# A change to a kernel

A Trainium2 kernel in raw Bass. Each change is traced through the code before it is run; then its result is given, and at the end why.

## The inputs

From the reference program:

~~~python
kernel_name = 'mk_seq_postln_d1_jaxref_r8_f9eae1'
_drawn_inputs = setup_inputs
def setup_inputs(seed: int=0):
    np.random.seed(seed)
    _w = jnp.asarray
    def _L0_attn_setup():
        import jax, jax.numpy as jnp
        import numpy as np
        import math
        B, S, HID = (2, 500, 128)
        H, W, STRIDE = (16, 64, 32)
        D = HID // H
        key = jax.random.key(seed)
        ks = jax.random.split(key, 10)
        std = 0.02
        inp = {'hidden_states': jax.random.normal(ks[0], (B, S, HID), dtype=jnp.float32), 'Wq': jax.random.normal(ks[1], (HID, HID), dtype=jnp.float32) * std, 'bq': jnp.zeros((HID,), dtype=jnp.float32), 'Wk': jax.random.normal(ks[2], (HID, HID), dtype=jnp.float32) * std, 'bk': jnp.zeros((HID,), dtype=jnp.float32), 'Wv': jax.random.normal(ks[3], (HID, HID), dtype=jnp.float32) * std, 'bv': jnp.zeros((HID,), dtype=jnp.float32), 'Wo': jax.random.normal(ks[4], (HID, HID), dtype=jnp.float32) * std, 'bo': jnp.zeros((HID,), dtype=jnp.float32), 'pos_bias': jax.random.normal(ks[5], (H, W, W), dtype=jnp.float32) * std}
        return inp
    _L0_attn_in = _L0_attn_setup()
    def _L0_ffn_setup():
        import jax, jax.numpy as jnp
        import numpy as np
        TOP_K = 2
        key = jax.random.key(seed)
        k0, k1, k2, k3, k4 = jax.random.split(key, 5)
        B, S, D, H, E = (4, 256, 128, 256, 8)
        x = jax.random.normal(k0, (B, S, D), dtype=jnp.float32)
        router_w = jax.random.normal(k1, (E, D), dtype=jnp.float32) * D ** (-0.5)
        w_gate = jax.random.normal(k2, (E, D, H), dtype=jnp.float32) * D ** (-0.5)
        w_up = jax.random.normal(k3, (E, D, H), dtype=jnp.float32) * D ** (-0.5)
        w_down = jax.random.normal(k4, (E, H, D), dtype=jnp.float32) * H ** (-0.5)
        return {'x': x, 'router_w': router_w, 'w_gate': w_gate, 'w_up': w_up, 'w_down': w_down}
    _L0_ffn_in = _L0_ffn_setup()
    _d = {'L0_attn_hidden_states': _L0_attn_in['hidden_states'], 'L0_attn_Wq': _L0_attn_in['Wq'], 'L0_attn_bq': _L0_attn_in['bq'], 'L0_attn_Wk': _L0_attn_in['Wk'], 'L0_attn_bk': _L0_attn_in['bk'], 'L0_attn_Wv': _L0_attn_in['Wv'], 'L0_attn_bv': _L0_attn_in['bv'], 'L0_attn_Wo': _L0_attn_in['Wo'], 'L0_attn_bo': _L0_attn_in['bo'], 'L0_attn_pos_bias': _L0_attn_in['pos_bias'], 'L0_ffn_router_w': _L0_ffn_in['router_w'], 'L0_ffn_w_gate': _L0_ffn_in['w_gate'], 'L0_ffn_w_up': _L0_ffn_in['w_up'], 'L0_ffn_w_down': _L0_ffn_in['w_down']}
    _x0 = _d['L0_attn_hidden_states']
    _d['L0_attn_hidden_states'] = jax.random.normal(jax.random.fold_in(jax.random.key(seed), 1), (32, 256, 128), dtype=_x0.dtype)
    del _x0
    return _d
def setup_inputs(seed=0):
    import zlib
    import numpy as np
    out = dict(_drawn_inputs(seed))
    spreads = {'L0_attn_bq': (0.0, 0.8),
     'L0_attn_bk': (0.0, 2.0),
     'L0_attn_bv': (0.0, 0.1),
     'L0_attn_bo': (0.0, 0.1)}
    factors = {'L0_attn_Wq': 7.716, 'L0_attn_Wk': 7.525, 'L0_attn_pos_bias': 26.638}
    for name, (base, spread) in spreads.items():
        noise = np.random.default_rng([zlib.crc32(name.encode()), seed]).standard_normal(out[name].shape)
        drawn = base * np.exp(spread * noise) if base else spread * noise
        out[name] = jnp.asarray(drawn.astype(out[name].dtype))
    for name, factor in factors.items():
        out[name] = (out[name] * factor).astype(out[name].dtype)
    return out
~~~

## The kernel

This version passes the check below. Parts that the changes do not touch are left out, as marked.

~~~python
from contextlib import ExitStack
import math
import concourse.bass as bass
from concourse import mybir
F32 = mybir.dt.float32
F32R = mybir.dt.float32r
F16 = mybir.dt.float16
BF16 = mybir.dt.bfloat16
U32 = mybir.dt.uint32
I32 = mybir.dt.int32
ALU = mybir.AluOpType
ACT = mybir.ActivationFunctionType
AX_X = mybir.AxisListType.X
P = 128
B, S, DM = 32, 256, 128
# ... lines 16 to 47 left out
NU = len(UNITS)
# ... lines 49 to 55 left out
def build(nc, x, wq, bq, wk, bk, wv, bv, wo, bo, bias, bias_t, rw_t, wg, wu, wd, out):
# ... lines 57 to 62 left out
    with ExitStack() as ctx:
        def sb(name, shape, dt=F32):
            return ctx.enter_context(nc.sbuf_tensor(name, shape, dt))
        def sem(name):
            return ctx.enter_context(nc.semaphore(name))
        bank = [ctx.enter_context(nc.psum_tensor(f"bank{i}", [P, 512], F32)) for i in range(2)]
        score_ps = ctx.enter_context(nc.psum_tensor("score_ps", [P, 2, 512], F32))
        scoret_ps = ctx.enter_context(nc.psum_tensor("scoret_ps", [P, 2, 512], F32))
# ... lines 71 to 74 left out
        fold = sb("fold", [P, P], F16)
# ... lines 76 to 81 left out
        bias_hl = sb("bias_hl", [P, 2, 1024], F16)
# ... lines 83 to 93 left out
        def sb(name, shape, dt=F32):
            return attention.enter_context(nc.sbuf_tensor(name, shape, dt))
# ... lines 96 to 128 left out
        def reuse(tile, taken_up, *shape):
            n = math.prod(shape)
            part = tile[:, taken_up[0]:taken_up[0] + n]
            taken_up[0] += n
            return part.rearrange("p (a b) -> p a b", b=shape[1]) if len(shape) == 2 else part
# ... lines 134 to 169 left out
        dve_made = sem("dve_made")
# ... lines 171 to 210 left out
        def there(k):
            return not isinstance(k, int) or k < STEPS
# ... lines 213 to 215 left out
        def store_half(eng, k, par, n):
            eng.wait_ge(halves, 4 * k + 2 * n + 2)
            eng.nop(nofuse=True)
            for c in range(C):
                part = c % 2 if n == 0 else c // 2
                eng.dma_start(scratch[par, n, :, c, :, :].rearrange("j r t -> r j t"),
                              qk_hl[:, n, part, :]).then_inc(scratched, 16)
# ... lines 223 to 237 left out
        with nc.Block() as block:
            @block.sync
            def _(sp):
# ... lines 241 to 257 left out
                for n, src in ((0, bias), (1, bias_t)):
                    for rows in (0, 64):
                        sp.dma_start(prob[rows:rows + 64, n, :], src).then_inc(bias_in, 16)
# ... lines 261 to 292 left out
                def rows(k):
# ... lines 294 to 299 left out
                def step(i, par, first, last):
                    if there(i + 1):
                        stacks_t(i + 1, 1 - par)
                    if there(i + 2):
                        halves_out(i + 2, par)
                    if there(i + 3):
                        load(i + 3, 1 - par)
                    if there(i + 2):
                        landed(i + 2)
                        stacks_s(i + 2, par)
                    if there(i + 1):
                        rows(i + 1)
# ... lines 312 to 321 left out
                rows(0)
# ... lines 323 to 366 left out
            def _(pool):
# ... lines 368 to 380 left out
                link(pool.tensor_copy(fold[:, :], fold_f[:, :]))
# ... lines 382 to 441 left out
                def step(i, par, first, last):
# ... lines 443 to 450 left out
                    if there(i + 2):
# ... lines 452 to 456 left out
                    if there(i + 1):
# ... lines 458 to 517 left out
            def _(act):
# ... lines 519 to 531 left out
                def v_copy(k, par, n):
# ... lines 533 to 535 left out
                    for a in range(2):
                        rows = slice(64 * a, 64 * a + 64)
                        last = act.copy(v_sb[rows, par, u0:u1, :, a, 0:D],
                                        bank[n][rows, 0:(u1 - u0) * P].rearrange("p (u h d) -> p u h d", h=H, d=D))
                    last.then_inc(v_copied, 1)
                def x1_copy(k, par):
                    act.wait_ge(x1t_ps, k + 1)
                    act.copy(x1t_sb[:, :], bank[1 if there(k + 1) else 0][:, :]).then_inc(x1t_ready, 1)
# ... lines 544 to 547 left out
                def step(i, par, first, last):
                    if not first:
                        ctx_copy(i - 1)
                    for u in range(NU):
                        act.wait_ge(st_ready, NU * i + u + 1)
                        after(act, pv_done, NU * i + u - 1)
                        act.activation(prob[:, (par + u) % 2, :], scoret_ps[:, :, :].rearrange("p b c -> p (b c)"),
                                       ACT.Exp).then_inc(exp_done, 1)
                        if u == 0 and there(i + 2):
                            xt_copy(i + 2, par)
                        if u == 1 and there(i + 2):
                            qk_copy(i + 2)
                        if u == 2 and there(i + 1):
# ... lines 561 to 569 left out
                    if there(i + 1):
# ... lines 571 to 586 left out
                def silu(s):
                    act.wait_ge(gate_ps, s + 1)
                    after(act, h_done, s - 1)
                    act.activation(silu_sb[:, s % 2, :], (score_ps, scoret_ps)[s % 2][:, 0, :], ACT.Silu).then_inc(silu_done, 1)
# ... lines 591 to 625 left out
            def _(dve):
# ... lines 627 to 637 left out
                dve.tensor_copy(bias_hl[:, :, :], prob[:, :, :]).then_inc(dve_made, 1)
                dve.wait_ge(dve_made, 1)
                dve.tensor_tensor(bias_hl[64:128, :, :], prob[64:128, :, :], bias_hl[64:128, :, :],
                                  ALU.subtract).then_inc(dve_made, 1)
                clear(1)
                def maximum(k, par, v, ps=score_ps):
                    dve.wait_ge(s_ready, NU * k + v + 1)
                    dve.tensor_reduce(neg_max[:, par, :, v, :], ps[:, :, :].rearrange("p b (h k) -> p b h k", k=W),
# ... lines 646 to 690 left out
                def top_two(k):
                    dve.wait_ge(logit_ps, k + 1)
                    settle(dve)
                    link(dve.tensor_copy(logit[:, :, :], bank[1 if there(k + 1) else 0][:, 0:TT * E].rearrange("p (t e) -> p t e", t=TT)), k, 1)
# ... lines 695 to 739 left out
                def step(i, par, first, last):
                    for u in range(TURNS):
                        if there(i + 1):
# ... lines 743 to 747 left out
                        if u == NU and there(i + 2):
# ... lines 749 to 851 left out
                def hidden(s):
# ... lines 853 to 855 left out
                    dve.tensor_tensor(h_sb[:, s % HBUF, :, :].rearrange("p c t -> p (c t)"), silu_sb[:, s % 2, :],
                                      (score_ps, scoret_ps)[s % 2][:, 1, :], ALU.mult).then_inc(h_done, 1)
# ... lines 858 to 868 left out
                for v in range(NU):
                    maximum(0, 0, v, (score_ps, scoret_ps)[v % 2])
# ... lines 871 to 910 left out
                for s in range(SLOT_CHUNKS - LATE, SLOT_CHUNKS):
                    scale(s)
            @block.tensor
            def _(pe):
                pe.wait_ge(ident_made, 1)
                def turn_x(k, par):
                    pe.wait_ge(x_in, 16 * (k + 1))
                    after(pe, qk_copied, 2 * k)
                    after(pe, v_copied, 2 * (k - 1))
                    for t in range(TT):
                        last = pe.transpose(bank[1][:, t * P:(t + 1) * P], x_sb[:, par, t, :], ident[:, :])
                    last.then_inc(xt_ps, 1)
                def project_qk(k, par):
                    after(pe, maxt_ready, k - 1)
                    after(pe, res_done, k - 2)
                    pe.wait_ge(xt_ready, k + 1)
                    for n, w in enumerate((w_q, w_k)):
                        if k == 0:
                            pe.wait_ge(w_turned, n + 1)
                        pe.matmul(bank[n][:, :], w[:, :], xt_sb[:, par, :], start=True, stop=True).then_inc(qk_ps, 1)
                def turn_x1(k, par):
                    pe.wait_ge(x1_done, k + 1)
                    if there(k + 3):
                        pe.wait_ge(qk_copied, 2 * (k + 4))
                    else:
                        pe.wait_ge(v_copied, min(2 * (k + 2), 2 * STEPS))
                    for t in range(TT):
                        last = pe.transpose(bank[1 if there(k + 1) else 0][:, t * P:(t + 1) * P],
                                            rows_sb[:, k % 2, 0, t, 0:DM], ident[:, :])
                    last.then_inc(x1t_ps, 1)
                def logits(k):
                    pe.wait_ge(x1t_ready, k + 1)
                    for t in range(TT):
                        for quarter in range(4):
                            rows = slice(32 * quarter, 32 * quarter + 32)
                            last = pe.matmul(bank[1 if there(k + 1) else 0][rows, t * E:(t + 1) * E],
                                             x1t_sb[:, t * P + 32 * quarter:t * P + 32 * quarter + 32], rw_sb[:, :],
                                             start=True, stop=True)
                    last.then_inc(logit_ps, 1)
                def ranks(k):
                    pe.wait_ge(chain, LINKS * k + 6)
                    pe.wait_ge(res_done, k + 1)
                    if there(k + 2):
                        pe.wait_ge(maxt_ready, k + 3)
                    width = (TT + 1) * E
                    m = member[:, :, :].rearrange("p t e -> p (t e)")
                    pe.matmul(bank[0][:, 256:256 + width], tri[:, :], m, start=True, stop=False, skip_group_check=True)
                    for b in range(1, TT + 1):
                        last = pe.matmul(bank[0][:, 256 + b * E:256 + width], ones[:, :], m[:, 0:width - b * E],
                                         start=False, stop=True, skip_group_check=True)
                    last.then_inc(rank_ps, 1)
                def project_v(k, par, n):
                    if n == 1 and not (isinstance(k, int) and k < 2):
                        pe.wait_ge(chain, LINKS * (k - 2) + 1)
                    if isinstance(k, int) and k == STEPS - 1:
                        if n == 0:
                            pe.wait_ge(res_done, k - 1)
                        else:
                            pe.wait_ge(v_copied, 2 * k)
                    else:
                        pe.wait_ge(qk_copied, 2 * (k + 1) + n + 1)
                    u0, u1 = ((0, 4), (4, NU))[n]
                    for u in range(u0, u1):
                        a, b = UNITS[u]
                        cols = slice((u - u0) * P, (u - u0 + 1) * P)
                        if b == a + W:
                            last = pe.matmul(bank[n][:, cols], xt_sb[:, par, a:a + P], w_v[:, :], start=True, stop=True)
                        else:
                            for r, t0 in ((0, a), (W, b)):
                                last = pe.matmul(bank[n][r:r + W, cols], xt_sb[:, par, t0:t0 + W], w_v[:, :],
                                                 start=True, stop=True)
                    last.then_inc(v_ps, 1)
                def products(ps, par, u, a_of, b_of):
                    for g in range(G):
                        for n in range(2):
                            k = slice(64 * n, 64 * n + 64)
                            for a in range(2):
                                t0 = UNITS[u][a]
                                last = pe.matmul(ps[64 * a:64 * a + 64, n, 2 * g * W:2 * (g + 1) * W],
                                                 stack[k, par, a_of, g, t0:t0 + W],
                                                 blocks[k, par, b_of, g, 2 * n:2 * n + 2, t0:t0 + W],
                                                 start=False, stop=True, skip_group_check=True)
                    return last
                def bias_s(k, v, ps=score_ps, behind=0):
                    after(pe, max_done, NU * k + v - behind)
                    for n in range(2):
                        for a in range(2):
                            rows = slice(64 * a, 64 * a + 64)
                            pe.matmul(ps[rows, n, :], fold[:, rows], bias_hl[:, 0, n * 512:n * 512 + 512],
                                      start=True, stop=False, skip_group_check=True)
                def bias_t(i, u):
                    after(pe, exp_done, NU * i + u)
                    for n in range(2):
                        for a in range(2):
                            rows = slice(64 * a, 64 * a + 64)
                            pe.matmul(scoret_ps[rows, n, :], fold[:, rows], bias_hl[:, 1, n * 512:n * 512 + 512],
                                      start=True, stop=False, skip_group_check=True)
                def scores(k, par, v, ps=score_ps):
                    if v == 0:
                        pe.wait_ge(s_stacked, 80 * (k + 1))
                    products(ps, par, v, 0, 1).then_inc(s_ready, 1)
                def scores_t(i, par, u):
                    if u == 0:
                        pe.wait_ge(t_stacked, 80 * (i + 1))
                        pe.wait_ge(rows_in, 32 * (i + 1))
                    for n in range(2):
                        for a in range(2):
                            rows = slice(64 * a, 64 * a + 64)
                            pe.matmul(scoret_ps[rows, n, :], half[64 * n:64 * n + 64, rows],
                                      max_rows[64 * n:64 * n + 64, 8 * u:8 * u + 8, :].rearrange("p h q -> p (h q)"),
                                      start=False, stop=False, skip_group_check=True)
                    products(scoret_ps, par, u, 1, 0).then_inc(st_ready, 1)
                def values(i, par, u):
                    n = NU * i + u
                    pe.wait_ge(exp_done, n + 1)
                    if u == 0:
                        pe.wait_ge(v_copied, 2 * (i + 1))
                    after(pe, norm_done, n)
                    for pair in range(H // 2):
                        cols = slice(18 * pair, 18 * pair + 18)
                        for quarter in range(4):
                            rows = slice(32 * quarter, 32 * quarter + 32)
                            h, q0 = 2 * pair + quarter // 2, 32 * (quarter % 2)
                            last = pe.matmul(o_ps[rows, cols], prob[:, (par + u) % 2, h * W + q0:h * W + q0 + 32],
                                             v_sb[:, par, u, h, :, :].rearrange("p a d -> p (a d)"), start=True, stop=True)
                    last.then_inc(pv_done, 1)
                def context(i, par, u):
                    pe.wait_ge(norm_done, NU * i + u + 1)
                    if u == 0:
                        after(pe, ctxt_ready, i)
                    settle(pe)
                    for a in range(2):
                        t0 = UNITS[u][a]
                        for e in range(2):
                            rows = slice(64 * e, 64 * e + 64)
                            last = pe.matmul(ctx_ps[rows, t0:t0 + W],
                                             o_sb[:, (par + u) % 2, a, :, :].rearrange("p h d -> p (h d)"),
                                             diag[:, e, share(t0), :], start=(u == 0 and a == 0), stop=(u == NU - 1),
                                             skip_group_check=True)
                    last.then_inc(ctx_done, 1)
                def project_out(k):
                    pe.wait_ge(ctxt_ready, k + 1)
                    if there(k + 1):
                        pe.wait_ge(maxt_ready, k + 2)
                    after(pe, chain, LINKS * (k - 1) + 12)
                    for t in range(TT):
                        last = pe.matmul(bank[0][:, t * P:(t + 1) * P], ctxt_sb[:, t * P:(t + 1) * P], w_o[:, :],
                                         start=True, stop=True)
                    last.then_inc(wo_ps, 1)
                def turn_maxima(k, par):
                    pe.wait_ge(max_done, NU * (k + 1))
                    pe.wait_ge(v_copied, 2 * k + 1)
                    pe.transpose(bank[0][0:NU * H, 0:P], neg_max[:, par, :, :, :].rearrange("p n u h -> p (n u h)"),
                                 ident[:, :]).then_inc(maxt_ps, 1)
                def step(i, par, first, last):
                    for u in range(TURNS):
                        if u < NU:
                            if u or first:
                                bias_t(i, u)
                            scores_t(i, par, u)
                            v = u if first else u + 1
                            if there(i + 1) and v < NU:
                                bias_s(i + 1, v)
                                scores(i + 1, 1 - par, v)
                        if u == (NU if first else NU - 1) and there(i + 1):
                            turn_maxima(i + 1, 1 - par)
                        if u == 0:
                            if not first:
                                project_out(i - 1)
                            if there(i + 2):
                                turn_x(i + 2, par)
                        if u == NU and there(i + 2):
                            bias_s(i + 2, 0)
                            scores(i + 2, par, 0)
                        if u == NU and there(i + 1):
                            project_v(i + 1, 1 - par, 1)
                        if u == NU + 1:
                            if there(i + 1):
                                bias_t(i + 1, 0)
                        if u == NU and last:
                            turn(0)
                        if first and u == 2:
                            pe.wait_ge(constants, 1)
                        if u >= 2:
                            context(i, par, u - 2)
                        if 1 <= u <= NU:
                            values(i, par, u - 1)
                        if u == 1 and there(i + 2):
                            project_qk(i + 2, par)
                        if u == 2 and there(i + 1):
                            project_v(i + 1, 1 - par, 0)
                        if not first:
                            if u == 3:
                                turn_x1(i - 1, 1 - par)
                            if u == 4:
                                logits(i - 1)
                            if u == (6 if last else 7):
                                ranks(i - 1)
                def turn(s):
                    pe.wait_ge(load_in[s % XBUF], 16 * (s // XBUF + 1))
                    if s < 2 * HT * HBUF:
                        after(pe, x_low, s)
                    elif s == 2 * HT * HBUF:
                        pe.wait_ge(chain, LINKS * (STEPS - 1) + 12)
                    else:
                        pe.wait_ge(x_low, s - 1)
                    for q in range(HT):
                        last = pe.transpose(turned_ps(s)[:, q * P:(q + 1) * P], xin[:, s % XBUF, q, 0:DM], ident[:, :])
                    last.then_inc(xt2_ps, 1)
                def gate_up(s):
                    after(pe, h_done, s - 1)
                    pe.wait_ge(x_low, s + 1)
                    pe.wait_ge(w_ready, s + 1)
                    b, w = s % HBUF, s % WBUF
                    for n, signal in ((0, gate_ps), (1, up_ps)):
                        for hh in range(2):
                            cols = slice(n * HID + hh * P, n * HID + hh * P + P)
                            out_ps = (score_ps, scoret_ps)[s % 2][:, n, hh * HALF:(hh + 1) * HALF]
                            pe.matmul(out_ps, w_slot[:, w, 0, cols], x_lo[:, b, :], start=True, stop=False)
                            pe.matmul(out_ps, w_slot[:, w, 1, cols], x_hi[:, b, :], start=False, stop=False)
                            last = pe.matmul(out_ps, w_slot[:, w, 0, cols], x_hi[:, b, :], start=False, stop=True)
                        last.then_inc(signal, 1)
                def down(s, e):
                    pe.wait_ge(h_done, s + 1)
                    after(pe, scaled, s - 1)
                    y = (o_ps, ctx_ps)[s % 2]
                    for t in range(HT):
                        cols = slice(t * P, (t + 1) * P)
                        for c in range(2):
                            last = pe.matmul(y[:, cols], h_sb[:, s % HBUF, c, cols], wd_sb[:, e, c, :],
                                             start=(c == 0), stop=(c == 1))
                    last.then_inc(y_ps, 1)
                for k in range(2):
                    turn_x(k, k)
                    project_qk(k, k)
                pe.wait_ge(first_constants, 1)
                pe.wait_ge(consts_in, 16 * N_CONST)
                pe.wait_ge(rw_in, 16)
                project_v(0, 0, 0)
                project_v(0, 0, 1)
                pe.wait_ge(dve_made, 2)
                for v in range(NU):
                    bias_s(0, v, (score_ps, scoret_ps)[v % 2], 1)
                    scores(0, 0, v, (score_ps, scoret_ps)[v % 2])
                turn_maxima(0, 0)
                all_steps(pe, step)
# ... lines 1157 to 1178 left out
        def sb(name, shape, dt=F32):
            return ctx.enter_context(nc.sbuf_tensor(name, shape, dt))
# ... lines 1181 to 1273 left out
~~~

## The check

Each version is built for the chip and then run in the instruction-level simulator with its race detector on. The run must end, and the outputs must be finite and agree with the reference within bounds. A version can fail by a data race, a semaphore race, a deadlock, NaN or inf, wrong values, a read of memory that it has not written, or a refusal by the build. The simulator fills memory that was never written with NaN and refuses most reads of bytes that still belong to an earlier tile. The race detector takes semaphore waits and drains, with what follows from them, as order. Queue order serves between TensorE's matmuls and transposes, except in the row-tile case below; on another engine it does not order a compute instruction's write after an earlier compute instruction's read, whatever the distance. It also counts as data races, when nothing orders them, two engines on one PSUM bank and 32-partition quadrant, reads included; two matmuls from different row tiles of one tiling mode into one bank and quadrant; and two Pool instructions in which different Q7 cores both read or both write the same 16 partitions, the cores being counted from each operand's start partition. A wait on an engine's compute instruction covers its earlier compute instructions. Most reads of SBUF or PSUM bytes last written under another tensor's name are refused, padding included.

## Change 1, to the kernel above

~~~diff
--- before.py
+++ after.py
@@ -991,20 +991,21 @@
                                                  blocks[k, par, b_of, g, 2 * n:2 * n + 2, t0:t0 + W],
                                                  start=False, stop=True, skip_group_check=True)
                     return last
+                def bias_parts(ps, which):
+                    for part in range(2):
+                        for n in range(2):
+                            k = 64 * ((n + part) % 2)
+                            for a in range(2):
+                                rows = slice(64 * a, 64 * a + 64)
+                                pe.matmul(ps[rows, n, :], fold[k:k + 64, rows],
+                                          bias_hl[k:k + 64, which, n * 512:n * 512 + 512],
+                                          start=part == 0, stop=False, skip_group_check=True)
                 def bias_s(k, v, ps=score_ps, behind=0):
                     after(pe, max_done, NU * k + v - behind)
-                    for n in range(2):
-                        for a in range(2):
-                            rows = slice(64 * a, 64 * a + 64)
-                            pe.matmul(ps[rows, n, :], fold[:, rows], bias_hl[:, 0, n * 512:n * 512 + 512],
-                                      start=True, stop=False, skip_group_check=True)
+                    bias_parts(ps, 0)
                 def bias_t(i, u):
                     after(pe, exp_done, NU * i + u)
-                    for n in range(2):
-                        for a in range(2):
-                            rows = slice(64 * a, 64 * a + 64)
-                            pe.matmul(scoret_ps[rows, n, :], fold[:, rows], bias_hl[:, 1, n * 512:n * 512 + 512],
-                                      start=True, stop=False, skip_group_check=True)
+                    bias_parts(scoret_ps, 1)
                 def scores(k, par, v, ps=score_ps):
                     if v == 0:
                         pe.wait_ge(s_stacked, 80 * (k + 1))
~~~

### Trace

1. The diff, in order.
- A new helper `bias_parts(ps, which)` issues eight matmuls: `part` 0 and 1, `n` 0 and 1, `a` 0 and 1. It reads `fold[k:k + 64, rows]` and `bias_hl[k:k + 64, which, ...]` with `k = 64 * ((n + part) % 2)`, and writes `ps[rows, n, :]`.
- `bias_s` keeps `after(pe, max_done, NU * k + v - behind)` and replaces four matmuls of K=128 with `bias_parts(ps, 0)`. It touches `score_ps`, and in the prologue `scoret_ps` too.
- `bias_t` keeps `after(pe, exp_done, NU * i + u)` and calls `bias_parts(scoret_ps, 1)`.
- No semaphore, buffer or tag is added or removed.

2. Is the arithmetic unchanged? The old matmul contracted over partitions 0-127 of `fold` and `bias_hl`. For n=0 the new pair contracts over 0-63 (part 0, k=0) and then 64-127 (part 1, k=64). For n=1 it contracts over 64-127 first and then 0-63. Each bank receives both halves once, so the sum has the same terms and differs at most in fp32 rounding. This closes as correct in value, provided the two writes land in order.

3. Do the accumulate flags hold? `start=part == 0` gives True for the first write to each (n, a) and False for the second. With a=0 the output is partitions 0-63, quadrants 0 and 1; with a=1 it is 64-127, quadrants 2 and 3. The Trainium skill's PSUM page says `first_mm` clears the 2 KiB bank over the quadrants written only, so the a=1 start does not clear what a=0 set. The output is 512 fp32 columns, one whole bank, and all its bits are set before part 1 adds. `scores` and `scores_t` then add with `start=False` as before. No wrong sum comes from the flags.

4. Are the operands legal and written? `fold` is [128, 128] F16, so `fold[64:128, 64:128]` is a 64 by 64 stationary operand starting at partition 64. `bias_hl[64:128, which, n*512:n*512+512]` starts at the same partition and has 512 columns. With k=0 both start at 0. Both operands are F16. Output starts are 0 or 64. The same form is used by `half[64 * n:64 * n + 64, rows]` with `max_rows[64 * n:64 * n + 64, ...]`, so 64-row operands at these starts are expressible.
`bias_hl` is written by two DVE instructions, the second incrementing `dve_made` to 2, and `pe.wait_ge(dve_made, 2)` precedes the first `bias_s(0, 0, score_ps, 1)`. `fold` is written on Pool by a linked `tensor_copy`, and the PE order to it is the same as before, because the new reads are subsets of the old ones.

5. Which row tiles does each bank see? Contraction over 64 partitions puts the matmul on row tile 0 when k=0 and row tile 64 when k=64. The first trip is `bias_s(0, 0, score_ps, 1)`, in issue order:
- part 0, n=0, k=0: a=0 writes score bank 0, partitions 0-63; a=1 writes 64-127.
- part 0, n=1, k=64: a=0 and a=1 write score bank 1.
- part 1, n=0, k=64: a=0 writes score bank 0, partitions 0-63; a=1 writes 64-127.
- part 1, n=1, k=0: a=0 and a=1 write score bank 1.
So score bank 0, quadrants 0 and 1, receive a matmul from row tile 0 (number 1) and then one from row tile 64 (number 5). Both use the tiling mode of 64 rows by 64 columns.

6. Does anything order number 1 before number 5? Numbers 2, 3 and 4 lie between them, and none carries `then_inc`. There is no `wait_ge`, `settle` or `nop` inside `bias_parts`. The remaining candidate is TensorE queue order. The skill's PSUM page quotes AWS that different row tiles cannot access the same PSUM bank at the same time and that software has to synchronise them; it reports that two such writes into one bank and quadrant raise the collision error. The check likewise states that queue order does not serve across row tiles. The loop over `n` inside `part` puts two matmuls of the other bank between the pair, which is distance and not a wait. The pair is unordered.

7. Did the old code contain this pair? It used `fold[:, rows]`, K=128, so its bias matmuls occupied all row groups, a different tiling mode from the 64-row products. In `products`, `k = slice(64 * n, 64 * n + 64)` writes `ps[..., n, ...]`, which ties row tile 0 to bank 0 and row tile 64 to bank 1. `scores_t` follows the same pairing. No 64-row matmul crossed banks there. The new part 1 is the first to cross: k=64 into bank 0, k=0 into bank 1.

8. A second pair follows from part 1. After `bias_s(0, 0)`, `scores(0, 0, 0)` waits on `s_stacked` reaching 80. That is a wait for DMAs, which need not follow the bias matmuls. `products` then writes bank 0 from row tile 0, after part 1 wrote it from row tile 64. For v=1 there is no wait in `scores` at all, so bias part 1 and `products` on `scoret_ps` bank 0 are unordered as well.

9. Middle and last trips. For `bias_t(i, u)` with i in the middle and u=2, `after(pe, exp_done, NU * i + 2)` orders the ACT read of `scoret_ps` before part 0, but nothing sits between part 0 and part 1. `scores_t` at u=2 then writes bank 0 from row tile 0 with no wait either. The last step still runs `bias_t` for each u > 0 and repeats the pair. The cross-engine order with `max_done` and `exp_done` is intact, since the waits remain in front of all eight matmuls.

10. Could another failure come first? No increment count changed, so no new deadlock or semaphore race is visible. No space grew. Values would be right if the writes landed in order. The only fault found is the row-tile pair of step 6, present on every call and already at the first prologue `bias_s`; it depends on no left-out line. The forecast is a data race in PSUM on `score_ps` bank 0 between part 0 and part 1.

Verdict before the run: it fails with a data race (chance of passing: 4 in 100).

### Result

The version failed with a data race.

~~~text
PsumBankConflict: PSUM bank conflict (core 0): PE WRITE(score_ps) and the earlier PE WRITE(score_ps) both use PSUM bank 2, partitions 0-31, and nothing orders them: the earlier instruction is PE instruction #21 and engine PE is only synchronized with PE instructions through #12. PSUM collision: two Tensor Engine matmuls from different row tiles (stationary operands at SBUF partitions 0 and 64, tiling mode 64x64) write the same PSUM bank quadrant (partitions 0-63 and 0-63) without ordering. The PE array runs different row tiles of one tiling mode concurrently; on trn2 this is NRT error 1004 (PSUM_COLLISION) at 4 or more fp32 columns per matmul and silently wrong sums at 1-2 columns.
Prior Instruction I-9664 :  PE Matmult wait:S[dve_made]>=2 out=[dt.float32@score_ps_set:[[1024, 64], [1, 512]]] in=[dt.float16@bias_hl_set:[[2048, 64], [1, 512]], dt.float16@fold_set:[[128, 64], [1, 64]]] start_tensor_calc=True stop_tensor_calc=False tile_size=(64, 64) tile_position=(0, 0) 
Current Instruction I-9668 :  PE Matmult out=[dt.float32@score_ps_set:[[1024, 64], [1, 512]]] in=[dt.float16@bias_hl_set+131072:[[2048, 64], [1, 512]], dt.float16@fold_set+8192:[[128, 64], [1, 64]]] start_tensor_calc=False stop_tensor_calc=False tile_size=(64, 64) tile_position=(64, 0) 
~~~

## Trying a fix

Step 6 found this, and step 8 a second pair. PE #21, I-9664, is part 0 at row tile 0; I-9668 is part 1 at row tile 64, in PSUM bank 2. Part 1 needs a completion wait on part 0, and should use the row tile of `products`, `64 * n`, so one wait covers both pairs.

~~~diff
--- before.py
+++ after.py
@@ -169,4 +169,6 @@
         bqs_ready = sem("bqs_ready")
         dve_made = sem("dve_made")
+        bias_s_part = sem("bias_s_part")
+        bias_t_part = sem("bias_t_part")
         x_in = sem("x_in")
         xt_ps = sem("xt_ps")
@@ -992,19 +994,22 @@
                                                  start=False, stop=True, skip_group_check=True)
                     return last
-                def bias_parts(ps, which):
+                def bias_parts(ps, which, parted, count):
                     for part in range(2):
+                        if part == 1:
+                            last.then_inc(parted, 1)
+                            pe.wait_ge(parted, count)
                         for n in range(2):
-                            k = 64 * ((n + part) % 2)
+                            k = 64 * ((n + 1 - part) % 2)
                             for a in range(2):
                                 rows = slice(64 * a, 64 * a + 64)
-                                pe.matmul(ps[rows, n, :], fold[k:k + 64, rows],
-                                          bias_hl[k:k + 64, which, n * 512:n * 512 + 512],
-                                          start=part == 0, stop=False, skip_group_check=True)
+                                last = pe.matmul(ps[rows, n, :], fold[k:k + 64, rows],
+                                                 bias_hl[k:k + 64, which, n * 512:n * 512 + 512],
+                                                 start=part == 0, stop=False, skip_group_check=True)
                 def bias_s(k, v, ps=score_ps, behind=0):
                     after(pe, max_done, NU * k + v - behind)
-                    bias_parts(ps, 0)
+                    bias_parts(ps, 0, bias_s_part, NU * k + v + 1)
                 def bias_t(i, u):
                     after(pe, exp_done, NU * i + u)
-                    bias_parts(scoret_ps, 1)
+                    bias_parts(scoret_ps, 1, bias_t_part, NU * i + u + 1)
                 def scores(k, par, v, ps=score_ps):
                     if v == 0:
~~~

The wait covers all four part 0 matmuls, and part 1 then shares each bank's row tile with `products` and `scores_t`, where queue order serves. The calls run in ascending order, so counts `NU * k + v + 1` and `NU * i + u + 1` are exact. The next part 0 stays behind `max_done` or `exp_done`. Two more semaphores and left-out loop handling are the remaining risks, likely small. Chance of passing: 87 in 100.

The patched version passed the check.

The run confirms that the patched version passes the whole check; it was not run on a chip. The patch cures the fault: the wait puts completion of part 0 before part 1, and both halves stay. It gives up any overlap of part 1 with part 0. The swapped `k` was not tested without the wait. The forecast's ascending order across steps rests on the left-out `all_steps`, and its claim that the next part 0 stays behind `max_done` or `exp_done` rests on the left-out `after` and the left-out increments of `max_done`.

## Why change 1 failed

The rule comes from the PSUM page of the Trainium skill and the check text: two TensorE writes from different row tiles of one tiling mode into one bank and quadrant need an order, and queue order does not give it. Before the change, the K=128 bias matmuls spanned all the rows, and `products` and `scores_t` kept row tile 64n on bank n.

A chip can meet this fault too: the message gives NRT error 1004 at 4 or more fp32 columns per matmul for such writes, and here there are 512. This kernel was not run on a chip.

The trace in hindsight. The forecast was right, and steps 5 and 6 decided it. Step 4's order between Pool's write of `fold` and PE rests on left-out lines, and so does step 8's remark that `s_stacked` counts DMAs. Step 8's v=1 case does not, since `scores` waits only at v == 0. Step 10 calls the pair of step 6 the only fault found, although steps 8 and 9 had found a second: bias part 1 against `products` or `scores_t`. The failing run stopped before reporting that one. In the patched version part 1 shares their row tile, and the wait puts part 0 before them. Step 3's remark that all the bits are set before part 1 adds assumes the order that step 6 finds missing.

To carry over. When partial-K matmuls write one PSUM bank, accumulating or not, as after a full-K matmul is split, list the row tile of each write per bank and quadrant; if two row tiles of one tiling mode meet there, look for a semaphore wait or a drain that orders them, since TensorE queue order does not serve.
